# A change to a kernel

A Trainium2 kernel in raw Bass. Each change is traced through the code before it is run; then its result is given, and at the end why.

## The inputs

From the reference program:

~~~python
kernel_name = 'mk_seq_postln_d1_jaxref_r4_00a8a4'
_drawn_inputs = setup_inputs
def setup_inputs(seed: int=0):
    np.random.seed(seed)
    _w = jnp.asarray
    def _L0_attn_setup():
        import jax, jax.numpy as jnp
        import numpy as np
        import math
        D_MODEL = 1024
        NUM_HEADS = 32
        NUM_KV_HEADS = 8
        HEAD_DIM = D_MODEL // NUM_HEADS
        GROUP = NUM_HEADS // NUM_KV_HEADS
        SEQ_LEN = 512
        BATCH = 2
        ROPE_THETA = 10000.0
        def apply_rope(x, start_pos=0):
            b, h, s, hd = x.shape
            inv_freq = 1.0 / ROPE_THETA ** (jnp.arange(0, hd, 2, dtype=jnp.float32) / hd)
            pos = jnp.arange(start_pos, start_pos + s, dtype=jnp.float32)
            ang = pos[:, None] * inv_freq[None, :]
            cos = jnp.cos(ang).astype(x.dtype)
            sin = jnp.sin(ang).astype(x.dtype)
            xr = x[..., 0::2]
            xi = x[..., 1::2]
            out_r = xr * cos - xi * sin
            out_i = xr * sin + xi * cos
            return jnp.stack([out_r, out_i], axis=-1).reshape(b, h, s, hd)
        key = jax.random.key(seed)
        ks = jax.random.split(key, 5)
        qkv_dim = HEAD_DIM * (NUM_HEADS + 2 * NUM_KV_HEADS)
        scale = 1.0 / math.sqrt(D_MODEL)
        return {'x': jax.random.normal(ks[0], (BATCH, SEQ_LEN, D_MODEL), jnp.float32), 'w_qkv': jax.random.normal(ks[1], (qkv_dim, D_MODEL), jnp.float32) * scale, 'b_qkv': jax.random.normal(ks[2], (qkv_dim,), jnp.float32) * 0.01, 'w_o': jax.random.normal(ks[3], (D_MODEL, D_MODEL), jnp.float32) * scale, 'b_o': jax.random.normal(ks[4], (D_MODEL,), jnp.float32) * 0.01}
    _L0_attn_in = _L0_attn_setup()
    def _L0_ffn_setup():
        import jax, jax.numpy as jnp
        import numpy as np
        B, L, H, Dh, M = (4, 512, 16, 64, 256)
        D = H * Dh
        key = jax.random.key(seed)
        kx, ku, kd, kp = jax.random.split(key, 4)
        x = jax.random.normal(kx, (B, L, D), dtype=jnp.float32)
        up = jax.random.normal(ku, (H, Dh, M), dtype=jnp.float32)
        down = jax.random.normal(kd, (H, M, Dh), dtype=jnp.float32)
        perm = jax.random.permutation(kp, D)
        return {'x': x, 'up': up, 'down': down, 'perm': perm}
    _L0_ffn_in = _L0_ffn_setup()
    _d = {'L0_attn_x': _L0_attn_in['x'], 'L0_attn_w_qkv': _L0_attn_in['w_qkv'], 'L0_attn_b_qkv': _L0_attn_in['b_qkv'], 'L0_attn_w_o': _L0_attn_in['w_o'], 'L0_attn_b_o': _L0_attn_in['b_o'], 'L0_ffn_up': _L0_ffn_in['up'], 'L0_ffn_down': _L0_ffn_in['down'], 'L0_ffn_perm': _L0_ffn_in['perm']}
    _x0 = _d['L0_attn_x']
    _d['L0_attn_x'] = jax.random.normal(jax.random.fold_in(jax.random.key(seed), 1), (2, 2048, 1024), dtype=_x0.dtype)
    del _x0
    return _d
def setup_inputs(seed=0):
    import zlib
    import numpy as np
    out = dict(_drawn_inputs(seed))
    spreads = {}
    factors = {'L0_attn_b_qkv': 4.73, 'L0_attn_b_o': 5.895}
    for name, (base, spread) in spreads.items():
        noise = np.random.default_rng([zlib.crc32(name.encode()), seed]).standard_normal(out[name].shape)
        drawn = base * np.exp(spread * noise) if base else spread * noise
        out[name] = jnp.asarray(drawn.astype(out[name].dtype))
    for name, factor in factors.items():
        out[name] = (out[name] * factor).astype(out[name].dtype)
    return out
~~~

## The kernel

This version passes the check below. Parts that the changes do not touch are left out, as marked.

~~~python
from contextlib import ExitStack
import concourse.bass as bass
import numpy as np
from concourse import mybir
from concourse.alu_op_type import AluOpType as ALU
F32 = mybir.dt.float32
F32R = mybir.dt.float32r
I32 = mybir.dt.int32
U32 = mybir.dt.uint32
ACT = mybir.ActivationFunctionType
AX = mybir.AxisListType
P = 128
B, S, D = 2, 2048, 1024
T = B * S
H, KV, HD = 32, 8, 32
HALF = HD // 2
CH = 512
NCH = T // CH
CPB = S // CH
KT = D // P
NKV = KV * HD
QK_PAIRS = (H + KV) * HALF // P
HPT = P // HALF
EPS = 1e-5
LOWEST = -3.0e38
FH, FD, FM = 16, 64, 256
DMA = 16
def ds(start, size):
    return bass.ds(start, size)
def wait_apart(eng, sem, value, passed):
    eng.wait_ge(sem, value)
    eng.sem_inc(passed, 1)
def project(nc, x_chunks, wqkvT, bias_qk, bias_v, cos, sin, qk_halves, v_keys):
    with ExitStack() as ctx:
        def sb(name, shape, dt):
            return ctx.enter_context(nc.sbuf_tensor(name, shape, dt))
        def sem(name):
            return ctx.enter_context(nc.semaphore(name))
# ... lines 39 to 54 left out
        ps_qk = ctx.enter_context(nc.psum_tensor("ps_qk", [P, 2, 2, CH], F32))
        ps_v = ctx.enter_context(nc.psum_tensor("ps_v", [P, 2, CH], F32))
# ... lines 57 to 80 left out
        def _(sp):
            def load_x(c):
                sp.dma_start(x_in[:, :, :], x_chunks[ds(c, 1)].rearrange("c (k p) t -> p (c k) t", p=P)).then_inc(x_loaded, DMA)
# ... lines 84 to 91 left out
            sp.sem_inc(qk_stored, 4 * DMA)
            for i in range(2):
                sp.sem_inc(v_stored[i], DMA)
            for it in range(ITER):
                for u in range(2):
                    c = it * 2 + u
                    tok = (c % CPB) * CH
                    sp.wait_ge(rope_mul, c * QK_PAIRS + 2)
                    sp.dma_start(trig[:, 0, :], cos[:, ds(tok, CH)]).then_inc(trig_loaded, DMA)
                    sp.dma_start(trig[:, 1, :], sin[:, ds(tok, CH)]).then_inc(trig_loaded, DMA)
                    sp.wait_ge(x_split, c + 1)
                    load_x((c + 1) % NCH)
                    for j in range(QK_PAIRS):
                        sp.wait_ge(rope_lo, c * QK_PAIRS + j + 2)
                        for v in range(4):
                            sp.dma_start(qk_halves[ds(c // CPB, 1), j * HPT:(j + 1) * HPT, v, :, ds(tok, CH)]
                                         .rearrange("b h i t -> (b h) i t"),
                                         halves[:, v, :].bitcast(F32)).then_inc(qk_stored, DMA)
                    for t in range(CH // P):
                        sp.wait_ge(v_added, c * 4 + t + 5)
                        sp.dma_start(v_keys[ds(c // CPB, 1), :, :, ds((c % CPB) * 4 + t, 1), :]
                                     .rearrange("b g p k d -> p (b g) (k d)"),
                                     v_out[:, t % 2, :].rearrange("p (g d) -> p g d", d=HD)).then_inc(v_stored[t % 2], DMA)
# ... lines 115 to 119 left out
        def _(act):
            def split_w(n):
                act.wait_ge(w_loaded[n % 2], DMA * (n // 2 + 1))
                act.activation(w_hi[:, rows_of(n), cols_of(n)], w_in[:, n % 2, :, :], ACT.Copy).then_inc(w_hi_done, 1)
            def split_x(c, u):
                act.wait_ge(x_loaded, (c + 1) * DMA)
                act.wait_ge(v_ready, c * 2)
                act.activation(x_hi[:, u, :, :], x_in[:, :, :], ACT.Copy).then_inc(x_hi_done, 1)
# ... lines 128 to 130 left out
            act.activation(x_hi[:, 0, :, :], x_in[:, :, :], ACT.Copy).then_inc(x_hi_done, 1)
            for n in range(2, 2 * NB):
                split_w(n)
            for it in range(ITER):
                for u in range(2):
                    c = it * 2 + u
                    for j in range(QK_PAIRS):
# ... lines 138 to 142 left out
                        act.activation(halves[:, 0:2, :], rot, ACT.Copy).then_inc(rope_hi, 1)
        @block.gpsimd
        def _(pool):
            pool.sem_inc(rope_lo, 1)
            for it in range(ITER):
                for u in range(2):
                    for j in range(QK_PAIRS):
                        n = (it * 2 + u) * QK_PAIRS + j
                        pool.wait_ge(rope_mul, n + 3)
                        pool.tensor_tensor(prod[:, 0, :], prod[:, 0, :], prod[:, 2, :], ALU.subtract).then_inc(rope_sum, 1)
                        pool.tensor_tensor(prod[:, 1, :], prod[:, 1, :], prod[:, 3, :], ALU.add).then_inc(rope_sum, 1)
# ... lines 154 to 156 left out
        def _(dve):
            dve.sem_inc(rope_mul, 2)
            dve.sem_inc(v_added, 4)
# ... lines 160 to 172 left out
            for it in range(ITER):
                for u in range(2):
                    c = it * 2 + u
                    for j in range(QK_PAIRS):
# ... lines 177 to 183 left out
                        for k, (part, table) in enumerate(((0, 0), (1, 0), (1, 1), (0, 1))):
                            ins = dve.scalar_tensor_tensor(
                                out=prod[:, k, :], in0=ps_qk[:, j % 2 if u == 0 else (j + QK_PAIRS) % 2, part, :],
                                scalar=bqk[:, 2 * j + part:2 * j + part + 1], in1=trig[:, table, :],
                                op0=ALU.add, op1=ALU.mult)
                        ins.then_inc(rope_mul, 1)
                    for t in range(CH // P):
# ... lines 191 to 193 left out
                        dve.tensor_tensor(v_out[:, t % 2, :], ps_v[:, t // 2, (t % 2) * NKV:(t % 2 + 1) * NKV],
                                          bv[:, :], ALU.add).then_inc(v_added, 1)
        @block.tensor
        def _(pe):
            pe.sem_inc(v_ready, 2)
            for it in range(ITER):
                for u in range(2):
                    c = it * 2 + u
                    pe.wait_ge(x_split, c + 1)
                    for j in range(QK_PAIRS):
                        n = c * QK_PAIRS + j
                        pe.wait_ge(w_split, 2 * (j + 1))
                        pe.wait_ge(rope_mul, n + 1)
                        for part in range(2):
                            cols = slice((2 * j + part) * P, (2 * j + part + 1) * P)
                            terms = [(w, x, k) for k in range(KT) for w, x in ((w_hi, x_hi), (w_hi, x_lo), (w_lo, x_hi))]
                            for i, (w, x, k) in enumerate(terms):
                                ins = pe.matmul(ps_qk[:, j % 2 if u == 0 else (j + QK_PAIRS) % 2, part, :], w[:, k, cols], x[:, u, k, :],
                                                start=(i == 0), stop=(i == len(terms) - 1))
                        ins.then_inc(qk_ready, 1)
                    pe.wait_ge(w_split, 2 * NB)
                    for t in range(CH // P):
                        if t % 2 == 0:
                            pe.wait_ge(v_added, c * 4 + t + 2)
                        cols = slice(2 * QK_PAIRS * P, NW)
                        terms = [(w, x, k) for k in range(KT) for w, x in ((w_hi, x_hi), (w_lo, x_hi), (w_hi, x_lo))]
                        for i, (w, x, k) in enumerate(terms):
                            ins = pe.matmul(ps_v[:, t // 2, (t % 2) * NKV:(t % 2 + 1) * NKV],
                                            x[:, u, k, t * P:(t + 1) * P], w[:, k, cols],
                                            start=(i == 0), stop=(i == len(terms) - 1))
# ... lines 224 to 245 stand in the diff
    return units + [("rows", CPB - 1)]
# ... lines 247 to 303 stand in the diff
        inverses_out = sem("inverses_out")
        wo_index_in = sem("wo_index_in")
        wo_gathered = sem("wo_gathered")
        wo_turned = sem("wo_turned")
        wo_hi_done = sem("wo_hi_done")
# ... lines 309 to 439 stand in the diff
                w = min(CH, (t + 1) * P - g * CH)
                if g == t * P // CH:
                    wait_apart(dve, m_ready, p * NUNIT + n + 1, dve_passed)
                    dve.tensor_tensor_reduce(scratch[:, n % MB, 0:w], ps_m[:, n % MB, 0:w], causal[:, CH - w:CH], 1.0, LOWEST,
                                             ALU.add, ALU.max, part_max[:, j, t, g:g + 1]).then_inc(m_used, 1)
# ... lines 445 to 451 stand in the diff
                dve.wait_ge(m_used, p * NUNIT + n + 1 + MB)
                dve.tensor_reduce(neg_max[:, :, :], part_max[:, :, c * TPC:(c + 1) * TPC, :], AX.X, ALU.max, negate=True).then_inc(max_step, 1)
                dve.wait_ge(max_step, done + 1)
                dve.tensor_copy(max_halves[:, 0, :, :], neg_max[:, :, :]).then_inc(max_step, 1)
                dve.wait_ge(max_step, done + 2)
# ... lines 457 to 503 stand in the diff
                    pe.wait_ge(wo_split, i - 3)
                for t in range(CH // P):
# ... lines 506 to 556 stand in the diff
    def __init__(self, nc, ctx, ones, number, added, ahead):
        def sem(name):
            return ctx.enter_context(nc.semaphore(f"{name}_{number}"))
        self.ones, self.added, self.ahead = ones, added, ahead
        self.squares = ctx.enter_context(nc.sbuf_tensor(f"norm_squares_{number}", [P, KT, CH], F32))
        self.total = ctx.enter_context(nc.sbuf_tensor(f"norm_total_{number}", [P, 2, CH], F32))
        self.mean = ctx.enter_context(nc.sbuf_tensor(f"norm_mean_{number}", [P, CH], F32))
        self.root = ctx.enter_context(nc.sbuf_tensor(f"norm_root_{number}", [P, CH], F32))
        self.eps = ctx.enter_context(nc.sbuf_tensor(f"norm_eps_{number}", [P, 1], F32))
        self.psum = ctx.enter_context(nc.psum_tensor(f"norm_psum_{number}", [P, 2, CH], F32))
        self.tallied = sem("norm_tallied")
        self.summed = sem("norm_summed")
        self.centred = sem("norm_centred")
        self.squared = sem("norm_squared")
        self.rooted = sem("norm_rooted")
        self.scaled = sem("norm_scaled")
    def start_pe(self, pe):
        pe.sem_inc(self.summed, 2)
    def start_dve(self, dve):
        dve.sem_inc(self.scaled, 1)
    def add(self, pool, n, i, tile, src):
        total = self.total[:, i, :]
        before = n * 2 * (KT - 1) + i * (KT - 1) + tile - 1
        if tile == 1:
            pool.wait_ge(self.summed, 2 * n + 1 + i)
            pool.tensor_tensor(total, src[:, 0, :], src[:, 1, :], ALU.add).then_inc(self.tallied, 1)
        else:
            pool.wait_ge(self.tallied, before)
            pool.tensor_tensor(total, total, src[:, tile, :], ALU.add).then_inc(self.tallied, 1)
    def pool_z(self, pool, n, z, tiles):
        for tile in tiles:
            pool.wait_ge(self.added, n * KT + tile + 1 + self.ahead)
            self.add(pool, n, 0, tile, z)
    def pool_squares(self, pool, n):
        for tile in range(1, KT):
            pool.wait_ge(self.squared, n * NPIECE + tile // PIECE + 1)
            self.add(pool, n, 1, tile, self.squares)
    def pe(self, pe, n, i):
        pe.wait_ge(self.tallied, (n * 2 + i + 1) * (KT - 1))
        pe.matmul(self.psum[:, i, :], self.ones, self.total[:, i, :], start=True, stop=True).then_inc(self.summed, 1)
    def pe_squares(self, pe, n):
        for tile in range(KT):
            pe.wait_ge(self.squared, n * NPIECE + tile // PIECE + 1)
            ins = pe.matmul(self.psum[:, 1, :], self.ones, self.squares[:, tile, :], start=(tile == 0), stop=(tile == KT - 1))
        ins.then_inc(self.summed, 1)
    def piece(self, z, i):
        return z[:, i * PIECE:(i + 1) * PIECE, :]
    def dve_centre(self, dve, n, z):
        dve.wait_ge(self.summed, n * 2 + 3)
        dve.tensor_scalar(self.mean[:, :], self.psum[:, 0, :], 1.0 / D, None, ALU.mult).then_inc(self.centred, 1)
# ... lines 607 to 613 left out
    def act_root(self, act, n):
        act.wait_ge(self.summed, n * 2 + 4)
        act.wait_ge(self.scaled, n * (NPIECE + 1) + 1)
        act.activation(self.root[:, :], self.psum[:, 1, :], ACT.Sqrt, bias=self.eps[:, :], scale=1.0 / D).then_inc(self.rooted, 1)
    def dve_invert(self, dve, n):
        dve.wait_ge(self.rooted, n + 1)
        dve.reciprocal(self.root[:, :], self.root[:, :]).then_inc(self.scaled, 1)
# ... lines 621 to 626 left out
def chunks(eng, chunk, slots, before, after):
    for c in range(before):
        chunk(c, c % slots, c, True)
    assert (NCH - before - after) % slots == 0
    for it in range((NCH - before - after) // slots):
        for u in range(slots):
            chunk(it * slots + u + before, (u + before) % slots, before, True)
    for c in range(NCH - after, NCH):
        chunk(c, c % slots, before, c < NCH - 1)
ZS = 3
def mix(nc, x_chunks, att_o, att_l, att_inv, w_hi, w_lo, bias_o, perm, x1_hi, x1_lo):
    with ExitStack() as ctx:
        def sb(name, shape, dt):
            return ctx.enter_context(nc.sbuf_tensor(name, shape, dt))
        def sem(name):
            return ctx.enter_context(nc.semaphore(name))
# ... lines 643 to 650 left out
        rows = sb("rows3", [P, KT], I32)
        ones = sb("ones3", [P, P], F32)
        ps = ctx.enter_context(nc.psum_tensor("ps3", [P, 4, CH], F32))
# ... lines 654 to 656 left out
        sums_in = sem("sums_in3")
        inverted = sem("inverted3")
# ... lines 659 to 676 left out
        norm = Norm(nc, ctx, ones[:, :], 1, tile_used, 4)
        sums = norm.mean[:, :]
        block = ctx.enter_context(nc.Block())
        @block.sync
        def _(sp):
            def att_source(c, tiles):
                return att_o[ds(c // CPB, 1), tiles.start * P // HD:tiles.stop * P // HD, :, ds((c % CPB) * CH, CH)] \
                    .rearrange("b (k h) d t -> (b h d) k t", h=P // HD)
            def inv_source(c, k):
                return att_inv[ds(c // CPB, 1), k * P // HD:(k + 1) * P // HD, ds((c % CPB) * CH, CH)] \
                    .rearrange("b h t -> (b h) t").unsqueeze(1).to_broadcast([P // HD, HD, CH])
            def load_att(c):
                sp.dma_start(att[:, :, :], att_source(c, slice(0, KT))).then_inc(att_loaded, DMA)
# ... lines 690 to 693 left out
            def store(c, slot):
                for done, x1, src, stored in ((x_hi_done, x1_hi, x_hi[:, :, :].bitcast(F32), hi_stored),
# ... lines 696 to 724 left out
        def _(act):
# ... lines 726 to 749 left out
        def _(pool):
# ... lines 751 to 779 left out
        def _(dve):
# ... lines 781 to 838 left out
        def _(pe):
# ... lines 840 to 842 left out
            def chunk(c, slot, past, more):
                for m in range(KT):
                    pe.wait_ge(tile_used, c * KT + m + 1)
                    for k in range(KT):
                        if m == 0:
                            pe.wait_ge(a_split, c * KT + k + 1)
                        for i, (w, a) in enumerate(((w_hi, a_hi), (w_hi, a_lo), (w_lo, a_hi))):
                            ins = pe.matmul(ps[:, m % 4, :], w[:, k, m * P:(m + 1) * P], a[:, k, :],
# ... lines 851 to 862 left out
def feed(nc, x1_hi, x1_lo, perm, up, down, eye_pair, out):
    with ExitStack() as ctx:
        def sb(name, shape, dt):
            return ctx.enter_context(nc.sbuf_tensor(name, shape, dt))
        def sem(name):
            return ctx.enter_context(nc.semaphore(name))
        MT = FM // P
        NP2 = FH // 2
        GROUPS = 4
# ... lines 872 to 880 left out
        rows = sb("rows4", [P, KT], I32)
        ones = sb("ones4", [P, P], F32)
        ps_u = ctx.enter_context(nc.psum_tensor("ps_u", [P, 2, MT, CH], F32))
        ps_d = ctx.enter_context(nc.psum_tensor("ps_d", [P, 2, CH], F32))
# ... lines 885 to 905 left out
        def heads(g):
            return slice(g * HPG, (g + 1) * HPG)
        @block.sync
        def _(sp):
            def load(c, slot, groups=range(GROUPS)):
                for g in groups:
                    for half, src in enumerate((x1_hi, x1_lo)):
                        sp.dma_start(t_st[half * FD:(half + 1) * FD, slot, heads(g), :].bitcast(F32),
                                     src[ds(c, 1), heads(g).start * FD:heads(g).stop * FD, :]
                                     .rearrange("c (h d) t -> d (c h) t", d=FD)).then_inc(t_loaded[slot][g], DMA)
# ... lines 916 to 930 left out
        def _(act):
# ... lines 932 to 956 left out
        def _(pool):
# ... lines 958 to 989 left out
        def _(dve):
# ... lines 991 to 1024 left out
        def _(pe):
            pe.sem_inc(down_ready, 2)
            norm.start_pe(pe)
            def down_pair(c, i, slot):
# ... lines 1029 to 1033 left out
                for m in range(MT):
                    for half in range(2):
                        h = 2 * i + half
                        ins = pe.matmul(ps_d[half * FD:(half + 1) * FD, i % 2, :], w_dn[:, h, m, :], act_out[:, h % 4, m, :],
                                        start=False, stop=(m == MT - 1), skip_group_check=True)
                ins.then_inc(down_ready, 1)
            def chunk(c, slot, past, more):
                for h in range(FH):
# ... lines 1042 to 1046 left out
                    for m in range(MT):
                        for i, w in enumerate((up_hi, up_lo)):
                            ins = pe.matmul(ps_u[:, h % 2, m, :], w[:, h, m * P:(m + 1) * P], t_st[:, slot, h, :], start=(i == 0), stop=(i == 1))
# ... lines 1050 to 1066 left out
def build(nc, arrays, phases=4):
# ... lines 1068 to 1074 left out
    qk_halves = kept("qk_halves", [B, H + KV, 4, HALF, S])
    v_keys = kept("v_keys", [B, KV, P, S // P, HD])
    att_o = kept("att_o", [B, H, HD, S])
    att_l = kept("att_l", [B, H, S])
# ... lines 1079 to 1091 left out
def host_layout(L0_attn_x, L0_attn_w_qkv, L0_attn_b_qkv, L0_attn_w_o, L0_attn_b_o, L0_ffn_up, L0_ffn_down, L0_ffn_perm):
    c = np.ascontiguousarray
    rows = np.arange((H + KV) * HD).reshape(QK_PAIRS, HPT, HALF, 2).transpose(0, 3, 1, 2).reshape(-1)
    perm = np.asarray(L0_ffn_perm)
    order = np.concatenate([rows, np.arange((H + KV) * HD, (H + 2 * KV) * HD)])
# ... lines 1097 to 1123 left out
~~~

## The check

Each version is built for the chip and then run in the instruction-level simulator with its race detector on. The run must end, and the outputs must be finite and agree with the reference within bounds. A version can fail by a data race, a semaphore race, a deadlock, NaN or inf, wrong values, a read of memory that it has not written, or a refusal by the build. The simulator fills memory that was never written with NaN and refuses most reads of bytes that still belong to an earlier tile. The race detector takes semaphore waits and drains, with what follows from them, as order. Queue order serves between TensorE's matmuls and transposes, except in the row-tile case below; on another engine it does not order a compute instruction's write after an earlier compute instruction's read, whatever the distance. It also counts as data races, when nothing orders them, two engines on one PSUM bank and 32-partition quadrant, reads included; two matmuls from different row tiles of one tiling mode into one bank and quadrant; and two Pool instructions in which different Q7 cores both read or both write the same 16 partitions, the cores being counted from each operand's start partition. A wait on an engine's compute instruction covers its earlier compute instructions. Most reads of SBUF or PSUM bytes last written under another tensor's name are refused, padding included.

## Change 1, to the kernel above

~~~diff
--- before.py
+++ after.py
@@ -224,22 +224,24 @@
                         if t % 2 == 1:
                             ins.then_inc(v_ready, 1)
 QT = S // P
-SLOTS = 2
-NPAIR = B * H // 2
+NQ = B * KV
+GRP = H // KV
 STEPS = [(c, kt) for c in range(CPB) for kt in range((c + 1) * CH // P)]
 NSTEP = len(STEPS)
+TOTAL = NQ * NSTEP
 CHUNK_END = [STEPS.index((c, (c + 1) * CH // P - 1)) + 1 for c in range(CPB)]
 ROWS = 3 * HD
-RING = 4
-OB, MB = 1, 3
+RING = 5
+MB = 2
 TPC = CH // P
 ROWS_AFTER = 5
-LEAD = 17
+LEAD = 20
 LAG = 2
+SUM_LAG = 4
 def units_of_maxima():
     units = []
     for c in range(CPB):
-        mine = [(j, t, g) for t in range(c * TPC, (c + 1) * TPC) for g in range(c + 1) for j in range(2)]
+        mine = [(j, t, g) for t in range(c * TPC, (c + 1) * TPC) for g in range(c + 1) for j in range(GRP)]
         if c:
             mine.insert(ROWS_AFTER, ("rows", c - 1))
         units += mine
@@ -247,57 +249,75 @@
 UNITS = units_of_maxima()
 NUNIT = len(UNITS)
 assert NUNIT % MB == 0
-def units_before(step):
+def units_before(place):
     width = [CH - max(kt * P - c * CH, 0) for c, kt in STEPS]
     width = width[LEAD:] + width[:LEAD]
-    return NUNIT if step == NSTEP else (NUNIT - 1) * sum(width[:step]) // sum(width[:-1])
+    return NUNIT if place == NSTEP else (NUNIT - 1) * sum(width[:place]) // sum(width[:-1])
 EARLY = units_before(NSTEP - LEAD)
-def units_at(step):
-    own = range(units_before(NSTEP - LEAD + step), units_before(NSTEP - LEAD + step + 1)) if step < LEAD else ()
-    nxt = range(units_before(step - LEAD), units_before(step - LEAD + 1)) if step >= LEAD else ()
-    return own, nxt
-BETWEEN = {0: (0, 0, 0, 0), 1: (0, 0, 0, 1), 2: (0, 1, 0, 1), 3: (1, 1, 0, 1), 4: (1, 1, 1, 1)}
-EARLY_ROWS = [c for c in range(CPB) if UNITS.index(("rows", c)) < EARLY]
+def units_at(x):
+    p, step = divmod(x, NSTEP)
+    if step < LEAD:
+        return p, range(units_before(NSTEP - LEAD + step), units_before(NSTEP - LEAD + step + 1))
+    if p + 1 < NQ:
+        return p + 1, range(units_before(step - LEAD), units_before(step - LEAD + 1))
+    return p, range(0)
+def step_of_rows(p, c):
+    n = UNITS.index(("rows", c))
+    return next((x for x in range(max(p - 1, 0) * NSTEP, TOTAL) if units_at(x)[0] == p and n in units_at(x)[1]), -1)
+def place(x):
+    p, step = divmod(x, NSTEP)
+    c, kt = STEPS[step]
+    return p, c, kt, max(kt * P - c * CH, 0)
+def ends_chunk(x):
+    return 0 <= x < TOTAL and x % NSTEP + 1 in CHUNK_END
 def attend(nc, qk_halves, v_keys, identity, w_o, perm, wo_hi, wo_lo, att_o, att_l, att_inv):
     with ExitStack() as ctx:
         def sb(name, shape, dt):
             return ctx.enter_context(nc.sbuf_tensor(name, shape, dt))
         def sem(name):
             return ctx.enter_context(nc.semaphore(name))
-        q_st = sb("q_st", [P, SLOTS, 2, S], F32R)
-        k_st = sb("k_st", [P, SLOTS, S], F32R)
-        v_st = sb("v_st", [P, SLOTS, QT, 2 * HD], F32)
-        probs = sb("probs", [P, RING, 2, CH], F32)
+        q_st = sb("q_st", [P, CPB, GRP, CH], F32R)
+        k_st = sb("k_st", [P, 2, S], F32R)
+        v_st = sb("v_st", [P, 2, QT, HD], F32)
+        probs = sb("probs", [P, RING, GRP, CH], F32)
+        pairs = sb("pairs", [P, 2, GRP, CH], F32)
         o_sb = sb("o_sb", [P, 2, CH], F32)
+        l_sb = sb("l_sb", [P, 2, CH], F32)
+        ones = sb("ones", [P, HD], F32)
         ident = sb("ident", [P, P], F32)
         causal = sb("causal", [P, CH], F32)
         scratch = sb("scratch", [P, MB, CH], F32)
-        part_max = sb("part_max", [P, 2, QT, CPB], F32)
-        neg_max = sb("neg_max", [P, 2, TPC], F32)
-        max_halves = sb("max_halves", [P, 2, 2, TPC], F32R)
-        max_rows = sb("max_rows", [2 * 2 * TPC, P], F32R)
+        part_max = sb("part_max", [P, GRP, QT, CPB], F32)
+        neg_max = sb("neg_max", [P, GRP, TPC], F32)
+        max_halves = sb("max_halves", [P, 2, GRP, TPC], F32R)
+        max_rows = sb("max_rows", [2 * GRP * TPC, P], F32R)
         sums = sb("sums", [P, CH], F32)
         wo_rows = sb("wo_rows", [P, KT], I32)
-        wo_in = sb("wo_in", [P, KT, D], F32)
+        wo_in = probs[:, 0:4, :, :].rearrange("p r h c -> p (r h c)").rearrange("p (k d) -> p k d", k=KT)
         ps_s = ctx.enter_context(nc.psum_tensor("ps_s", [P, 2, 2, CH], F32))
-        ps_o = ctx.enter_context(nc.psum_tensor("ps_o", [P, OB, CH], F32))
+        ps_o = ctx.enter_context(nc.psum_tensor("ps_o", [P, CH], F32))
+        ps_l = ctx.enter_context(nc.psum_tensor("ps_l", [P, CH], F32))
         ps_m = ctx.enter_context(nc.psum_tensor("ps_m", [P, MB, CH], F32))
         causal_ready = sem("causal_ready")
         ones_ready = sem("ones_ready")
         ident_in = sem("ident_in")
-        loaded = [sem(f"loaded{i}") for i in range(SLOTS)]
+        q_loaded = [sem(f"q_loaded{c}") for c in range(CPB)]
+        kv_loaded = [sem(f"kv_loaded{i}") for i in range(2)]
         s_ready = sem("s_ready")
         exp_done = sem("exp_done")
         masked = sem("masked")
         pv_done = sem("pv_done")
+        added = sem("added")
+        summed = sem("summed")
         o_copied = sem("o_copied")
+        l_copied = sem("l_copied")
         o_stored = [sem(f"o_stored{i}") for i in range(2)]
+        l_stored = [sem(f"l_stored{i}") for i in range(2)]
         m_ready = sem("m_ready")
         m_used = sem("m_used")
         max_step = sem("max_step")
         rows_loaded = sem("rows_loaded")
         dve_passed = sem("dve_passed")
-        pool_passed = sem("pool_passed")
         block = ctx.enter_context(nc.Block())
         sums_in = sem("sums_in")
         inverted = sem("inverted")
@@ -309,131 +329,156 @@
         wo_split = sem("wo_split")
         WO_BANKS = [(k, m) for k in range(KT) for m in range(0, D, CH)]
         NDIAG = CPB * TPC
-        LOADS = 7
-        ROW_LOADS = 4
-        def stages(eng, stage):
-            for it in range(NPAIR // 2 - 1):
-                for s in range(SLOTS):
-                    stage(it, s, True)
-            stage(NPAIR // 2 - 1, 0, True, invert=True)
-            stage(NPAIR // 2 - 1, 1, False)
+        Q_LOADS, KV_LOADS, ROW_LOADS = 2, 3, 2
+        def diagonals_to(x):
+            p, step = divmod(x, NSTEP)
+            return p * NDIAG + sum(kt * P >= c * CH for c, kt in STEPS[:step + 1])
         @block.sync
         def _(sp):
-            def where(it, s):
-                return it // KV, it % KV, (it % KV) * 4 + 2 * s
-            def load(it, s):
-                b, g, h = where(it, s)
-                head = qk_halves[ds(b, 1), ds(g + H, 1)].rearrange("b h v i t -> (b h v i) t")
-                sp.dma_start(k_st[0:2 * HD, s, :].bitcast(F32), head).then_inc(loaded[s], DMA)
-                sp.dma_start(k_st[2 * HD:3 * HD, s, :].bitcast(F32), head[0:HD, :]).then_inc(loaded[s], DMA)
-                for j in range(2):
-                    head = qk_halves[ds(b, 1), ds(h + j, 1)].rearrange("b h v i t -> (b h v i) t")
-                    sp.dma_start(q_st[0:HD, s, j, :].bitcast(F32), head[0:HD, :]).then_inc(loaded[s], DMA)
-                    sp.dma_start(q_st[HD:3 * HD, s, j, :].bitcast(F32), head).then_inc(loaded[s], DMA)
-                sp.dma_start(v_st[:, s, :, 0:HD], v_keys[ds(b, 1), ds(g, 1)].rearrange("b g p k d -> (b g p) k d")).then_inc(loaded[s], DMA)
-            def load_rows(p, s, c):
+            def load_q(p, c):
+                b, g = divmod(p, KV)
+                heads = qk_halves[b, g * GRP:(g + 1) * GRP, :, :, c * CH:(c + 1) * CH]
+                sp.dma_start(q_st[0:HD, c, :, :].bitcast(F32), heads[:, 0:2].rearrange("h v i t -> (v i) h t")).then_inc(q_loaded[c], DMA)
+                sp.dma_start(q_st[HD:ROWS, c, :, :].bitcast(F32), heads.rearrange("h v i t -> (v i) h t")).then_inc(q_loaded[c], DMA)
+            def load_kv(p):
+                b, g = divmod(p, KV)
+                head = qk_halves[b, g + H].rearrange("v i t -> (v i) t")
+                sp.dma_start(k_st[0:2 * HD, p % 2, :].bitcast(F32), head).then_inc(kv_loaded[p % 2], DMA)
+                sp.dma_start(k_st[2 * HD:ROWS, p % 2, :].bitcast(F32), head[0:HD, :]).then_inc(kv_loaded[p % 2], DMA)
+                sp.dma_start(v_st[:, p % 2, :, :], v_keys[b, g]).then_inc(kv_loaded[p % 2], DMA)
+            def load_rows(p, c):
                 sp.wait_ge(m_used, p * NUNIT + UNITS.index(("rows", c)) + 1 + MB)
                 for half in range(2):
-                    for j in range(2):
-                        first = (2 * half + j) * TPC
-                        sp.dma_start(q_st[ROWS + half:ROWS + half + 1, s, j, c * CH:(c + 1) * CH].rearrange("a (t q) -> a t q", q=P).bitcast(F32),
-                                     max_rows[first:first + TPC, :].bitcast(F32)).then_inc(rows_loaded, DMA)
-            def store_o(it, s, p, c):
-                b, _, h = where(it, s)
-                sp.wait_ge(o_copied, p * CPB + c + 1 + OB)
-                for j in range(2):
-                    first = 2 * HD * j
-                    sp.dma_start(att_o[ds(b, 1), ds(h + j, 1), :, c * CH:(c + 1) * CH].rearrange("b h d t -> (b h d) t"),
-                                 o_sb[first:first + HD, c % 2, :]).then_inc(o_stored[c % 2], DMA)
-                    sp.dma_start(att_l[ds(b, 1), ds(h + j, 1), c * CH:(c + 1) * CH].rearrange("b h t -> (b h) t"),
-                                 o_sb[first + HD:first + HD + 1, c % 2, :]).then_inc(o_stored[c % 2], DMA)
+                    first = half * GRP * TPC
+                    sp.dma_start(q_st[ROWS + half:ROWS + half + 1, c, :, :].rearrange("a h (t q) -> a (h t) q", q=P).bitcast(F32),
+                                 max_rows[first:first + GRP * TPC, :].bitcast(F32)).then_inc(rows_loaded, DMA)
+            def store_o(x):
+                p, c, _, _ = place(x)
+                b, g = divmod(p, KV)
+                n = p * CPB + c
+                sp.wait_ge(o_copied, n + 1)
+                sp.dma_start(att_o[b, g * GRP:(g + 1) * GRP, :, c * CH:(c + 1) * CH].rearrange("h d t -> (h d) t"),
+                             o_sb[:, n % 2, :]).then_inc(o_stored[n % 2], DMA)
+            def store_l(x):
+                p, c, _, _ = place(x)
+                b, g = divmod(p, KV)
+                n = p * CPB + c
+                sp.wait_ge(l_copied, n + 1)
+                sp.dma_start(att_l[b, g * GRP:(g + 1) * GRP, c * CH:(c + 1) * CH], l_sb[0:P:HD, n % 2, :]).then_inc(l_stored[n % 2], DMA)
             sp.dma_start(wo_rows[:, :], perm).then_inc(wo_index_in, DMA)
+            load_kv(0)
+            load_q(0, 0)
             sp.dma_start(ident[:, :], identity).then_inc(ident_in, DMA)
-            for i in range(2):
-                sp.sem_inc(o_stored[i], 4 * DMA)
-            sp.sem_inc(rows_loaded, ROW_LOADS * DMA)
-            load(0, 0)
-            for c in EARLY_ROWS:
-                load_rows(0, 0, c)
-            def stage(it, s, more, invert=False):
-                p = it * 2 + s
-                late = [c for c in range(CPB) if c not in EARLY_ROWS]
-                load_rows(p, s, late[0])
-                if more:
-                    sp.wait_ge(pv_done, p * NSTEP + RING)
-                    load(*((it, 1) if s == 0 else (it + 1, 0)))
-                if invert:
+            for c in range(1, CPB):
+                load_q(0, c)
+            for c in range(CPB):
+                if step_of_rows(0, c) < 0:
+                    load_rows(0, c)
+            for x in range(TOTAL + SUM_LAG + 1):
+                p, step = divmod(x, NSTEP)
+                if x < TOTAL and step == 2 and p + 1 < NQ:
+                    if p:
+                        sp.wait_ge(pv_done, p * NSTEP)
+                    load_kv(p + 1)
+                if ends_chunk(x - 1) and (x - 1) // NSTEP + 1 < NQ:
+                    sp.wait_ge(s_ready, 2 * x)
+                    load_q((x - 1) // NSTEP + 1, place(x - 1)[1])
+                for q in (p, p + 1):
+                    for c in range(CPB):
+                        if q < NQ and x and step_of_rows(q, c) == x - 1:
+                            load_rows(q, c)
+                if ends_chunk(x - LAG - 1):
+                    store_o(x - LAG - 1)
+                if ends_chunk(x - SUM_LAG - 1):
+                    store_l(x - SUM_LAG - 1)
+                if x == TOTAL // 2 + 10:
                     for i in range(2):
-                        sp.wait_ge(o_stored[i], 4 * DMA * (NPAIR // B * CPB // 2 + 1))
+                        sp.wait_ge(l_stored[i], DMA * (NQ // B * CPB // 2))
                     sp.dma_start(sums[:, :], att_l[0].rearrange("h (q t) -> (h q) t", t=CH)).then_inc(sums_in, DMA)
-                store_o(it, s, p, 0)
-                store_o(it, s, p, 1)
-                for c in late[1:]:
-                    load_rows(p, s, c)
-                for c in EARLY_ROWS[:1] if more else ():
-                    load_rows(p + 1, 1 - s, c)
-                store_o(it, s, p, 2)
-                for c in EARLY_ROWS[1:] if more else ():
-                    load_rows(p + 1, 1 - s, c)
-                if invert:
+                if x == TOTAL // 2 + 24:
                     sp.wait_ge(inverted, 1)
                     sp.dma_start(att_inv[0].rearrange("h (q t) -> (h q) t", t=CH), sums[:, :]).then_inc(inverses_out, DMA)
-                store_o(it, s, p, 3)
-            stages(sp, stage)
+            store_l(TOTAL - 1)
             for i in range(2):
-                sp.wait_ge(o_stored[i], 4 * DMA * (NPAIR * CPB // 2 + 1))
+                sp.wait_ge(o_stored[i], DMA * (NQ * CPB // 2))
+                sp.wait_ge(l_stored[i], DMA * (NQ * CPB // 2))
             sp.wait_ge(inverses_out, DMA)
         @block.scalar
         def _(act):
-            act.sem_inc(exp_done, 2)
-            act.sem_inc(o_copied, OB)
             for i, (k, m) in enumerate(WO_BANKS):
                 act.wait_ge(wo_turned, i + 1)
                 act.activation(wo_hi[:, k, m:m + CH], ps_s[:, i // 2 % 2, i % 2, :], ACT.Copy).then_inc(wo_hi_done, 1)
-            def copy_o(p, c):
-                act.wait_ge(pv_done, p * NSTEP + CHUNK_END[c] + RING)
-                act.wait_ge(o_stored[c % 2], (p * 2 + c // 2 + 1) * 4 * DMA)
-                act.activation(o_sb[:, c % 2, :], ps_o[:, c % OB, :], ACT.Copy).then_inc(o_copied, 1)
-            def stage(it, s, more, invert=False):
-                p = it * 2 + s
-                for n, (c, kt) in enumerate(STEPS):
-                    off = max(kt * P - c * CH, 0)
-                    act.wait_ge(s_ready, p * NSTEP + n + 1)
-                    act.wait_ge(pv_done, p * NSTEP + n + 1)
-                    act.activation(probs[:, n % RING, :, off:CH], ps_s[:, n % 2, :, off:CH], ACT.Exp,
+            def exps(x):
+                off = place(x)[3]
+                if x >= RING:
+                    act.wait_ge(pv_done, x - RING + 1)
+                    act.wait_ge(added, 2 * ((x - RING) // 2 + 1))
+                for i in range(2):
+                    act.wait_ge(s_ready, 2 * x + i + 1)
+                    act.activation(probs[:, x % RING, 2 * i:2 * i + 2, off:CH], ps_s[:, i, :, off:CH], ACT.Exp,
                                    scale=HD ** -0.5).then_inc(exp_done, 1)
-                    if c and kt == 0:
-                        copy_o(p, c - 1)
-                copy_o(p, CPB - 1)
-            stages(act, stage)
+            def copy_o(x):
+                n = x // NSTEP * CPB + place(x)[1]
+                act.wait_ge(pv_done, x + 1)
+                if n >= 2:
+                    act.wait_ge(o_stored[n % 2], n // 2 * DMA)
+                act.activation(o_sb[:, n % 2, :], ps_o[:, :], ACT.Copy).then_inc(o_copied, 1)
+            def copy_l(x):
+                n = x // NSTEP * CPB + place(x)[1]
+                act.wait_ge(summed, x // 2 + 1)
+                if n >= 2:
+                    act.wait_ge(l_stored[n % 2], n // 2 * DMA)
+                act.activation(l_sb[:, n % 2, :], ps_l[:, :], ACT.Copy).then_inc(l_copied, 1)
+            for x in range(TOTAL + SUM_LAG):
+                if x < TOTAL:
+                    exps(x)
+                if ends_chunk(x - LAG):
+                    copy_o(x - LAG)
+                if ends_chunk(x - SUM_LAG + 1):
+                    copy_l(x - SUM_LAG + 1)
         @block.gpsimd
         def _(pool):
-            def stage(it, s, more, invert=False):
-                p = it * 2 + s
-                for n, (c, kt) in enumerate(STEPS):
-                    off = kt * P - c * CH
-                    if off >= 0:
-                        wait_apart(pool, exp_done, p * NSTEP + n + 3, pool_passed)
-                        diagonal = probs[:, n % RING, :, off:off + P]
-                        pool.affine_select(out=diagonal, in_=diagonal, compare_op=ALU.is_ge, fill=0.0, base=0,
-                                           pattern=[[0, 2], [1, P]], channel_multiplier=-1).then_inc(masked, 1)
             pool.memset(causal[:, :], 0.0).then_inc(causal_ready, 1)
             pool.wait_ge(causal_ready, 1)
             pool.affine_select(out=causal[:, CH - P:CH], in_=causal[:, CH - P:CH], compare_op=ALU.is_ge, fill=LOWEST,
                                base=0, pattern=[[-1, P]], channel_multiplier=1).then_inc(causal_ready, 1)
+            pool.memset(ones[:, :], 1.0).then_inc(causal_ready, 1)
             pool.wait_ge(wo_index_in, DMA)
-            pool.wait_ge(loaded[0], LOADS * DMA)
+            pool.wait_ge(kv_loaded[0], KV_LOADS * DMA)
+            pool.wait_ge(q_loaded[0], Q_LOADS * DMA)
             for k in range(KT):
                 pool.indirect_dma_start(wo_in[:, k, :], None, w_o,
                                         bass.IndirectOffsetOnAxis(ap=wo_rows[:, k:k + 1].bitcast(U32), axis=0)).then_inc(wo_gathered, DMA)
-            stages(pool, stage)
+            def mask(x):
+                off = place(x)[3]
+                pool.wait_ge(exp_done, 2 * x + 2)
+                diagonal = probs[:, x % RING, :, off:off + P]
+                pool.affine_select(out=diagonal, in_=diagonal, compare_op=ALU.is_ge, fill=0.0, base=0,
+                                   pattern=[[0, GRP], [1, P]], channel_multiplier=-1).then_inc(masked, 1)
+            def add_pair(x):
+                _, c, kt, off = place(x)
+                first = place(x - 1)[3]
+                pool.wait_ge(exp_done, 2 * x + 2)
+                if kt * P >= c * CH:
+                    pool.wait_ge(masked, diagonals_to(x))
+                if x >= 5:
+                    pool.wait_ge(summed, x // 2 - 1)
+                if first < off:
+                    pool.tensor_copy(pairs[:, x // 2 % 2, :, first:off], probs[:, (x - 1) % RING, :, first:off])
+                for i in range(2):
+                    heads = slice(2 * i, 2 * i + 2)
+                    pool.tensor_tensor(pairs[:, x // 2 % 2, heads, off:CH], probs[:, (x - 1) % RING, heads, off:CH],
+                                       probs[:, x % RING, heads, off:CH], ALU.add).then_inc(added, 1)
+            for x in range(TOTAL):
+                _, c, kt, _ = place(x)
+                if kt * P >= c * CH:
+                    mask(x)
+                if x % 2 == 1:
+                    add_pair(x)
         @block.vector
         def _(dve):
-            dve.sem_inc(m_used, MB)
             dve.memset(part_max[:, :, :, :], LOWEST)
-            dve.memset(k_st[ROWS:ROWS + 2, :, :].bitcast(F32), 1.0)
-            dve.memset(v_st[:, :, :, HD:2 * HD], 1.0).then_inc(ones_ready, 1)
-            dve.wait_ge(ones_ready, 1)
+            dve.memset(k_st[ROWS:ROWS + 2, :, :].bitcast(F32), 1.0).then_inc(ones_ready, 1)
             dve.wait_ge(causal_ready, 2)
             def unit(p, n):
                 j, t, g = UNITS[n]
@@ -445,7 +490,7 @@
                 else:
                     dve.wait_ge(m_ready, p * NUNIT + n + 1)
                     dve.tensor_reduce(part_max[:, j, t, g:g + 1], ps_m[:, n % MB, 0:w], AX.X, ALU.max).then_inc(m_used, 1)
-                if n + 1 < NUNIT and (j, t, g) == (1, (c := t // TPC) * TPC + TPC - 1, c):
+                if n + 1 < NUNIT and (j, t, g) == (GRP - 1, (c := t // TPC) * TPC + TPC - 1, c):
                     finish(p, c, n)
             def finish(p, c, n):
                 done = (p * CPB + c) * 3
@@ -457,47 +502,80 @@
                 dve.tensor_tensor(max_halves[:, 1, :, :], neg_max[:, :, :], max_halves[:, 0, :, :].bitcast(F32),
                                   ALU.subtract).then_inc(max_step, 1)
             def rows(p, n):
-                dve.wait_ge(rows_loaded, ROW_LOADS * DMA * (p * CPB + UNITS[n][1] + 1))
+                before = p * CPB + UNITS[n][1]
+                if before:
+                    dve.wait_ge(rows_loaded, ROW_LOADS * DMA * before)
                 dve.wait_ge(m_ready, p * NUNIT + n + 1)
-                dve.tensor_copy(max_rows[:, :], ps_m[0:4 * TPC, n % MB, 0:P]).then_inc(m_used, 1)
+                dve.tensor_copy(max_rows[:, :], ps_m[0:2 * GRP * TPC, n % MB, 0:P]).then_inc(m_used, 1)
             def maxima(p, ns):
                 for n in ns:
                     (rows if UNITS[n][0] == "rows" else unit)(p, n)
+            dve.sem_inc(m_used, MB)
             maxima(0, range(EARLY))
             for i, (k, m) in enumerate(WO_BANKS):
                 dve.wait_ge(wo_hi_done, i + 1)
                 dve.tensor_tensor(wo_lo[:, k, m:m + CH], ps_s[:, i // 2 % 2, i % 2, :], wo_hi[:, k, m:m + CH].bitcast(F32),
                                   ALU.subtract).then_inc(wo_split, 1)
-            def stage(it, s, more, invert=False):
-                p = it * 2 + s
-                for step in range(NSTEP):
-                    own, nxt = units_at(step)
-                    maxima(p, own)
-                    if more:
-                        maxima(p + 1, nxt)
-                    if invert and step == NSTEP // 2:
-                        dve.wait_ge(sums_in, DMA)
-                        dve.reciprocal(sums[:, :], sums[:, :]).then_inc(inverted, 1)
-            stages(dve, stage)
+            for x in range(TOTAL):
+                maxima(*units_at(x))
+                if x == TOTAL // 2 + 16:
+                    dve.wait_ge(sums_in, DMA)
+                    dve.reciprocal(sums[:, :], sums[:, :]).then_inc(inverted, 1)
         @block.tensor
         def _(pe):
-            def unit(p, s, n):
+            def unit(p, n):
                 pe.wait_ge(m_used, p * NUNIT + n + 1)
                 if UNITS[n][0] == "rows":
                     pe.wait_ge(max_step, (p * CPB + UNITS[n][1]) * 3 + 3)
-                    pe.transpose(ps_m[0:4 * TPC, n % MB, 0:P], max_halves[:, :, :, :].rearrange("p a j t -> p (a j t)").bitcast(F32),
+                    pe.transpose(ps_m[0:2 * GRP * TPC, n % MB, 0:P], max_halves[:, :, :, :].rearrange("p a j t -> p (a j t)").bitcast(F32),
                                  ident[:, :]).then_inc(m_ready, 1)
                 else:
                     j, t, g = UNITS[n]
+                    c = t // TPC
+                    if (j, t % TPC, g) == (0, 0, 0):
+                        pe.wait_ge(q_loaded[c], (p + 1) * Q_LOADS * DMA)
+                        if c == 0:
+                            pe.wait_ge(kv_loaded[p % 2], (p // 2 + 1) * KV_LOADS * DMA)
                     w = min(CH, (t + 1) * P - g * CH)
-                    pe.matmul(ps_m[:, n % MB, 0:w], q_st[0:ROWS, s, j, t * P:(t + 1) * P],
-                              k_st[0:ROWS, s, g * CH:g * CH + w], start=True, stop=True).then_inc(m_ready, 1)
-            pe.sem_inc(pv_done, RING)
+                    pe.matmul(ps_m[:, n % MB, 0:w], q_st[0:ROWS, c, j, t % TPC * P:(t % TPC + 1) * P],
+                              k_st[0:ROWS, p % 2, g * CH:g * CH + w], start=True, stop=True).then_inc(m_ready, 1)
+            def scores(x, j):
+                p, c, kt, off = place(x)
+                if j % 2 == 0:
+                    if j == 0 and kt == 0:
+                        pe.wait_ge(rows_loaded, (p * CPB + c + 1) * ROW_LOADS * DMA)
+                    if x:
+                        pe.wait_ge(exp_done, 2 * (x - 1) + j // 2 + 1)
+                ins = pe.matmul(ps_s[:, j // 2, j % 2, off:CH], k_st[0:ROWS + 2, p % 2, kt * P:(kt + 1) * P],
+                                q_st[0:ROWS + 2, c, j, off:CH], start=True, stop=True)
+                if j % 2 == 1:
+                    ins.then_inc(s_ready, 1)
+            def values(x):
+                p, c, kt, off = place(x)
+                if kt == 0 and x:
+                    pe.wait_ge(o_copied, p * CPB + c)
+                pe.wait_ge(exp_done, 2 * x + 2)
+                if kt * P >= c * CH:
+                    pe.wait_ge(masked, diagonals_to(x))
+                for j in range(GRP):
+                    ins = pe.matmul(ps_o[j * HD:(j + 1) * HD, off:CH], v_st[:, p % 2, kt, :], probs[:, x % RING, j, off:CH],
+                                    start=(kt == 0), stop=ends_chunk(x), skip_group_check=True)
+                ins.then_inc(pv_done, 1)
+            def pair_sums(x):
+                p, c, kt, _ = place(x)
+                off = place(x - 1)[3]
+                if kt == 1 and x > 1:
+                    pe.wait_ge(l_copied, p * CPB + c)
+                pe.wait_ge(added, 2 * (x // 2 + 1))
+                for j in range(GRP):
+                    ins = pe.matmul(ps_l[j * HD:(j + 1) * HD, off:CH], ones[:, :], pairs[:, x // 2 % 2, j, off:CH],
+                                    start=(kt == 1), stop=ends_chunk(x), skip_group_check=True)
+                ins.then_inc(summed, 1)
             pe.wait_ge(ident_in, DMA)
             pe.wait_ge(ones_ready, 1)
-            pe.wait_ge(loaded[0], LOADS * DMA)
+            pe.wait_ge(causal_ready, 3)
             for n in range(EARLY):
-                unit(0, 0, n)
+                unit(0, n)
             pe.wait_ge(wo_gathered, KT * DMA)
             for i, (k, m) in enumerate(WO_BANKS):
                 if i >= 4:
@@ -506,51 +584,19 @@
                     ins = pe.transpose(ps_s[:, i // 2 % 2, i % 2, t * P:(t + 1) * P], wo_in[:, m // P + t, k * P:(k + 1) * P], ident[:, :])
                 ins.then_inc(wo_turned, 1)
             pe.wait_ge(wo_split, len(WO_BANKS))
-            def stage(it, s, more, invert=False):
-                p = it * 2 + s
-                def scores(n, j):
-                    c, kt = STEPS[n]
-                    off = max(kt * P - c * CH, 0)
-                    if j == 0:
-                        if kt == 0:
-                            pe.wait_ge(rows_loaded, (p * CPB + c + 2) * ROW_LOADS * DMA)
-                        pe.wait_ge(exp_done, p * NSTEP + n + 1)
-                    ins = pe.matmul(ps_s[:, n % 2, j, off:CH], k_st[0:ROWS + 2, s, kt * P:(kt + 1) * P],
-                                    q_st[0:ROWS + 2, s, j, c * CH + off:(c + 1) * CH], start=True, stop=True)
-                    if j == 1:
-                        ins.then_inc(s_ready, 1)
-                def values(n, j):
-                    c, kt = STEPS[n]
-                    off = max(kt * P - c * CH, 0)
-                    if j == 0:
-                        if kt == 0:
-                            pe.wait_ge(o_copied, p * CPB + c + 1)
-                        pe.wait_ge(exp_done, p * NSTEP + n + 3)
-                        if kt * P >= c * CH:
-                            pe.wait_ge(masked, p * NDIAG + sum(b * P >= a * CH for a, b in STEPS[:n + 1]))
-                    ins = pe.matmul(ps_o[2 * HD * j:2 * HD * (j + 1), c % OB, off:CH], v_st[:, s, kt, :],
-                                    probs[:, n % RING, j, off:CH], start=(kt == 0), stop=(n + 1 in CHUNK_END),
-                                    skip_group_check=True)
-                    if j == 1:
-                        ins.then_inc(pv_done, 1)
-                for n in range(NSTEP + LAG):
-                    units = []
-                    if n < NSTEP:
-                        own, nxt = units_at(n)
-                        units = [(p, s, m) for m in own] + [(p + 1, 1 - s, m) for m in nxt if more]
-                    if n == LEAD and more:
-                        pe.wait_ge(loaded[1 - s], (it + 1 if s == 0 else it + 2) * LOADS * DMA)
-                    for slot, after in enumerate(BETWEEN[min(len(units), 4)]):
-                        if n < NSTEP and slot < 2:
-                            scores(n, slot)
-                        if n >= LAG and slot >= 2:
-                            values(n - LAG, slot - 2)
-                        for which in units[:after]:
-                            unit(*which)
-                        units = units[after:]
-                    for which in units:
-                        unit(*which)
-            stages(pe, stage)
+            for x in range(TOTAL + SUM_LAG):
+                p, ns = units_at(x) if x < TOTAL else (0, range(0))
+                done = 0
+                for j in range(GRP if x < TOTAL else 0):
+                    scores(x, j)
+                    upto = -(-len(ns) * (j + 1) // GRP)
+                    for n in ns[done:upto]:
+                        unit(p, n)
+                    done = upto
+                if 0 <= x - LAG < TOTAL:
+                    values(x - LAG)
+                if x - SUM_LAG + 1 > 0 and (x - SUM_LAG + 1) % 2 == 1:
+                    pair_sums(x - SUM_LAG + 1)
 PIECE = 2
 NPIECE = KT // PIECE
 class Norm:
~~~

### Trace

1. The hunks in order.
 - Constants: `SLOTS`, `NPAIR`, `OB` go; `NQ`=16, `GRP`=4, `TOTAL`, `RING`=5, `MB`=2, `LEAD`=20, `SUM_LAG`=4 come. Maxima units run over 4 heads.
 - Helpers: `units_at`, `step_of_rows`, `place`, `ends_chunk` work on a flat step x.
 - Buffers: new q_st, v_st, probs, pairs, l_sb, ones shapes; `wo_in` becomes a view of probs; PSUM ps_s, ps_o, ps_l, ps_m; new semaphores.
 - sync: loads and stores unrolled over x.
 - scalar: two exps per step, copies of ps_o and ps_l.
 - gpsimd: ones, mask, pair adds.
 - vector: priming moved, 4-head maxima, unrolled stages.
 - tensor: four column tiles for values and sums, flat loop.

2. Constants. NSTEP = 4+8+12+16 = 40 and TOTAL = 640. Units are 16+32+48+64+4 = 164, even, so `n % MB` keeps its parity across p. CHUNK_END is 4, 12, 24, 40. The rotated widths sum to 17408 and the divisor is 16896, so EARLY = 163·8704//16896 = 83. Rows units sit at 21, 54, 103, 163. The first two are early. Rows 2 falls at step 5 (chunk 2 starts at 12), and rows 3 at step 19 (chunk 3 starts at 24). For p+1, rows 0 falls at step 25 and rows 1 at step 32.

3. Space. PSUM is 4+1+1+2 = 8 banks. Visible SBUF growth: probs +24 KiB, pairs +16 KiB, l_sb +4 KiB; wo_in −32 KiB, v_st −4 KiB, scratch −2 KiB, a net of about 7 KiB. With 64 KiB for the two wo halves the named buffers make about 190 KiB against 208 KiB usable. Buffers outside this function are not printed.

4. Does the wo_in view collide with probs? It covers slots 0 to 3, 8192 floats, which equals KT·D. Its PE reads precede `ins.then_inc(wo_turned, 1)`, and ACT waits for all 16 of those before its first exp. Same tensor name; closed.

5. The probs ring. exp x=5 waits `pv_done` ≥ 1 and `added` ≥ 2: values(0) and pair (0,1) have finished with slot 0. At x=6, y=1, `added` ≥ 2 is again the right pair. Chunks have even length, so no pair spans two. Pool's copy of `first:off` and adds of `off:CH` are disjoint, and `added` comes after the copy. Reuse of pairs: x=5 waits `summed` ≥ 1, x=7 waits ≥ 2. Closed.

6. PSUM. `scores(1,0)` waits exp_done ≥ 1, the exp that read `ps_s[:, 0]`; j=2 waits ≥ 2. ps_o outputs sit at partitions 0, 32, 64, 96, with full K rows and one quadrant each, so `start=(kt == 0)` clears only its own quadrant. By the Trainium skill's PSUM page, groups in different quadrants of one bank are independent. At kt=0 values writes all 512 columns, and at kt=1 pair_sums starts from the off of step x−1, which is 0. `o_copied` ≥ n and `l_copied` ≥ n guard the reuse. Closed.

7. Loads. `load_q(p+1, c)` waits s_ready 2x, after the last score of that chunk; the units of (p, c) were issued earlier on PE. `load_kv(p+1)` waits pv_done ≥ 40p, after every use of the slot by p−1. Units of p+1 start at step 20 and wait `kv_loaded` and `q_loaded`. Rows of q_st: 32 high + 64 high/low against k's 64 + 32, the same pairing as before. DVE `rows` waits for the earlier `rows_loaded` total before max_rows is rewritten, so counts from different row loads do not mix.

8. The removed `dve.wait_ge(ones_ready, 1)`: does the part_max memset still precede later writes? PE waits `ones_ready` before its first unit, and DVE units wait `m_ready`; closed by that chain. ones is guarded by `causal_ready` ≥ 3. In `finish`, the waits on m_used and max_step stand.

9. Blocking cycles. SP at x needs only PE/ACT/DVE work of iterations ≤ x−1: store_o(x−3) needs ACT iteration x−1 and store_l(x−5) needs ACT x−2. PE at x needs exps(x−1). ACT's copy_o in iteration x needs values(x−2), issued in PE iteration x after scores that need exps(x−1). No cycle. The inversion: SP x=330 reads att_l[0]; the last batch-0 store_l was issued at x=324. n=32 (x=328) was issued only after ACT had waited `l_stored[0]` ≥ 256, and n=33 is not yet issued. Closed.

10. Operands. `l_sb[0:P:HD]` is a DMA source of 4 partitions in dim 0 with step 32, destination [4,512]. The skill's one-row step rule is for compute engines, and for DMA it takes partitions from dim 0; it names no refusal. The mask's affine_select is now behind a plain wait where `wait_apart` stood. The causal one has a plain wait too, with a smaller pattern; the wait itself orders it, but the reason for the old form is not shown.

11. End of the loops. ACT runs x to 643: copy_l(639) at x=642, once. PE runs pair_sums(639) at x=642 and values(639) at x=641. SP runs `for x in range(TOTAL + SUM_LAG + 1)`, so x = 0..644. `if ends_chunk(x - SUM_LAG - 1): store_l(x - SUM_LAG - 1)` at x=644 tests 639: 0 ≤ 639 < 640 and 639 % 40 + 1 = 40, true. So `store_l(639)` is issued inside the loop. After the loop stands `store_l(TOTAL - 1)`, the same store again. Is there an order between them? Each only does `sp.wait_ge(l_copied, 64)`, already met at the second; nothing waits on `l_stored[1]` between them.

12. Both DMAs write att_l[1, 28:32, 1536:2048] in DRAM. The Trainium skill's DMA page says that two DMAs through one engine or queue are not ordered in completion; only the completion semaphore orders them. This is a write-write overlap on every schedule. The bytes are equal, but the detector counts accesses.

13. The count also suffers. n=63 is the 32nd store on `l_stored[1]`; ACT's wait of 31·16 = 496 covers n=61. The final wait is 16·32 = 512 while 528 will arrive, so increments from either copy can meet it. That is a semaphore race too, at an instruction after the second DMA. The third consequence is that the last copy may still be writing when the phase ends.

14. Ranking. The duplicated store is certain. The overlapping DRAM write comes at the second DMA, before the final `l_stored` wait, so a data race is the likelier first report and the semaphore race the runner-up. Everything else traced closes, except the space total of step 3 and the operands and plain wait of step 10, left open. The forecast is a data race on att_l at the tail of attend, with some chance that the detector reports the count first or lets equal-queue writes by.

Verdict before the run: it fails with a data race (chance of passing: 13 in 100).

### Result

The version failed with a data race.

~~~text
RaceCondition: Single-core race (core 0)
WRITE(att_l) without proper synchronization with prior op WRITE(att_l) that updates l_stored1 to 512, but this WRITE only waited on l_stored1 >= 496. Both are SDMA packets (numbered per (queue, engine) ring, over the whole run, in the order their producers registered them): prior is packets on HWDGE queue of SP (qSPDynamicHW) engines 0,1,2,3 (#666 on engine 0); current is packets on HWDGE queue of SP (qSPDynamicHW) engines 0,1,2,3 (#667 on engine 0): same ring (engine 0), but no packet from #666 up to (not including) #667 carries DMB or WB, and a bit on the later packet itself orders nothing b [cut]
Prior Instruction I-4664 :  SP DMACopy wait:S[l_copied]>=64 out=[dt.float32@att_l_set+124416:[[2048, 4], [1, 512]]] in=[dt.float32@l_sb_set+512:[[32768, 4], [1, 512]]] queue=qSPDynamicHW mode=Copy oob_is_err=True cce_op=AluOpType.bypass single_packet=False ant_dge_precooked=False  update:S[l_stored1]+=16
Current Instruction I-4666 :  SP DMACopy wait:S[l_copied]>=64 out=[dt.float32@att_l_set+124416:[[2048, 4], [1, 512]]] in=[dt.float32@l_sb_set+512:[[32768, 4], [1, 512]]] queue=qSPDynamicHW mode=Copy oob_is_err=True cce_op=AluOpType.bypass single_packet=False ant_dge_precooked=False  update:S[l_stored1]+=16
~~~

## Trying a fix

Steps 11 to 13 found this fault: I-4664 and I-4666 are both `store_l(639)`, each waiting `l_copied` ≥ 64 and writing `att_l` offset 124416, with only `l_stored1` ≥ 496 behind the second. Dropping the store after the loop leaves one write and the final count of 512.

~~~diff
--- before.py
+++ after.py
@@ -399,5 +399,4 @@
                     sp.wait_ge(inverted, 1)
                     sp.dma_start(att_inv[0].rearrange("h (q t) -> (h q) t", t=CH), sums[:, :]).then_inc(inverses_out, DMA)
-            store_l(TOTAL - 1)
             for i in range(2):
                 sp.wait_ge(o_stored[i], DMA * (NQ * CPB // 2))
~~~

The loop reaches x = 644 and issues the last `store_l` there, so each `l_stored` semaphore receives 32 stores, exactly the 512 of the final wait. `o_stored` likewise ends at 512, and its last store is issued at x = 642. Nothing new is allocated and no wait is added. The remaining risk is a fault in the later phases, or a semaphore fault elsewhere in this rewrite, that the early stop hid; the counts recounted here give no sign of one. Chance of passing: 90 in 100.

The patched version passed the check.

The pass confirms that one store of the last sums is enough and that 32 increments of 16 meet the final wait. The check found no other fault behind the early stop; the patched version was not run on a chip. The patch cures the fault, adds no order and gives up nothing. Ending the loop at `TOTAL + SUM_LAG` and keeping the tail call would leave the same single store.

## Why change 1 failed

The rule that decides it is the DMA page's, named in step 12: a shared ring does not order a write after an earlier write; a wait for the first DMA's full completion count does. Before the change, each `stage` called `store_o(it, s, p, 3)` once, and the final `o_stored` waits counted every chunk's stores and the priming increment, with no surplus.

On a chip the doubled write alone carries equal bytes. The count is worse: each copy uses four engines, so by the skill's HWDGE rule 12 arrives at once from each, and 496 + 24 = 520 passes the wait for 512 before either has landed. Whether a later phase then reads stale sums depends on left-out lines and was not run.

The trace in hindsight. The forecast was right, and by the right cause. Steps 11 and 12 decided it and hold: the first found the second call, the other the missing order and the region.

Step 13's second fault, 528 arriving against a wait for 512, is real in the code. The message does not report it, and the patched version lacks it, since the same deletion removes the surplus. The pass also settles step 3's unprinted space total and, in the simulator, the stepped `l_sb[0:P:HD]` source and the plain mask wait of step 10, which had been left open.

To carry over. When a rewritten loop's range is extended to drain lagged work, evaluate the lagged condition at the last trip before keeping a tail call after the loop, and compare the total increments with the final wait.
